# A change to a kernel

A Trainium2 kernel in Tile. Each change is traced through the code before it is run; then its result is given, and at the end why.

## The inputs

From the reference program:

~~~python
kernel_name = 'mk_seq_postln_d1_jaxref_r8_d99791'
_drawn_inputs = setup_inputs
def setup_inputs(seed: int=0):
    np.random.seed(seed)
    _w = jnp.asarray
    def _L0_attn_setup():
        import jax, jax.numpy as jnp
        import numpy as np
        D_MODEL = 128
        N_HEADS = 16
        HEAD_DIM = D_MODEL // N_HEADS
        SCALE = HEAD_DIM ** (-0.5)
        MIN_VAL = jnp.finfo(jnp.float32).min
        def _split_heads(y):
            B, T, _ = y.shape
            return y.reshape(B, T, N_HEADS, HEAD_DIM).transpose(0, 2, 1, 3)
        key = jax.random.key(seed)
        ks = jax.random.split(key, 7)
        B, T = (1, 256)
        s = D_MODEL ** (-0.5)
        return {'x': jax.random.normal(ks[0], (B, T, D_MODEL), dtype=jnp.float32), 'Wq': jax.random.normal(ks[1], (D_MODEL, D_MODEL), dtype=jnp.float32) * s, 'Wk1': jax.random.normal(ks[2], (D_MODEL, D_MODEL), dtype=jnp.float32) * s, 'Wk2': jax.random.normal(ks[3], (D_MODEL, D_MODEL), dtype=jnp.float32) * s, 'Wv': jax.random.normal(ks[4], (D_MODEL, D_MODEL), dtype=jnp.float32) * s, 'Wo': jax.random.normal(ks[5], (D_MODEL, D_MODEL), dtype=jnp.float32) * s, 'lambda_logit': jnp.zeros((N_HEADS,), dtype=jnp.float32)}
    _L0_attn_in = _L0_attn_setup()
    def _L0_ffn_setup():
        import jax, jax.numpy as jnp
        import numpy as np
        E = 8
        K = 2
        D = 128
        H = 4 * D
        EPS = 1e-05
        TEMP = 1.5
        key = jax.random.key(seed)
        ks = jax.random.split(key, 6)
        B, T = (2, 256)
        x = jax.random.normal(ks[0], (B, T, D), dtype=jnp.float32)
        gamma = jnp.ones((D,), dtype=jnp.float32)
        beta = jnp.zeros((D,), dtype=jnp.float32)
        router_w = jax.random.normal(ks[1], (E, D), dtype=jnp.float32) * 0.02
        W1 = jax.random.normal(ks[2], (E, D, H), dtype=jnp.float32) * 0.02
        W2 = jax.random.normal(ks[3], (E, H, D), dtype=jnp.float32) * 0.02
        return {'x': x, 'gamma': gamma, 'beta': beta, 'router_w': router_w, 'W1': W1, 'W2': W2}
    _L0_ffn_in = _L0_ffn_setup()
    _d = {'L0_attn_x': _L0_attn_in['x'], 'L0_attn_Wq': _L0_attn_in['Wq'], 'L0_attn_Wk1': _L0_attn_in['Wk1'], 'L0_attn_Wk2': _L0_attn_in['Wk2'], 'L0_attn_Wv': _L0_attn_in['Wv'], 'L0_attn_Wo': _L0_attn_in['Wo'], 'L0_attn_lambda_logit': _L0_attn_in['lambda_logit'], 'L0_ffn_gamma': _L0_ffn_in['gamma'], 'L0_ffn_beta': _L0_ffn_in['beta'], 'L0_ffn_router_w': _L0_ffn_in['router_w'], 'L0_ffn_W1': _L0_ffn_in['W1'], 'L0_ffn_W2': _L0_ffn_in['W2']}
    _x0 = _d['L0_attn_x']
    _d['L0_attn_x'] = jax.random.normal(jax.random.fold_in(jax.random.key(seed), 1), (8, 512, 128), dtype=_x0.dtype)
    del _x0
    return _d
def setup_inputs(seed=0):
    import zlib
    import numpy as np
    out = dict(_drawn_inputs(seed))
    spreads = {'L0_attn_lambda_logit': (0.0, 0.8), 'L0_ffn_gamma': (1.0, 0.6), 'L0_ffn_beta': (0.0, 0.8)}
    factors = {'L0_ffn_router_w': 8.0, 'L0_ffn_W1': 8.0, 'L0_ffn_W2': 8.0}
    for name, (base, spread) in spreads.items():
        noise = np.random.default_rng([zlib.crc32(name.encode()), seed]).standard_normal(out[name].shape)
        drawn = base * np.exp(spread * noise) if base else spread * noise
        out[name] = jnp.asarray(drawn.astype(out[name].dtype))
    for name, factor in factors.items():
        out[name] = (out[name] * factor).astype(out[name].dtype)
    return out
~~~

## The kernel

This version passes the check below.

~~~python
from collections import deque
from contextlib import ExitStack
import concourse.bass as bass
import concourse.tile as tile
from concourse import mybir
from concourse.masks import make_causal_mask, make_identity
from concourse._compat import with_exitstack
F32 = mybir.dt.float32
BF16 = mybir.dt.bfloat16
AF = mybir.ActivationFunctionType
ALU = mybir.AluOpType
AX = mybir.AxisListType
PSUM = bass.MemoryType.PSUM
@with_exitstack
def kernel_body(
    ctx: ExitStack,
    tc: tile.TileContext,
    x: bass.AP,
    wq: bass.AP,
    wk: bass.AP,
    wv: bass.AP,
    wo: bass.AP,
    lam: bass.AP,
    gamma: bass.AP,
    beta: bass.AP,
    rw: bass.AP,
    w1: bass.AP,
    w2: bass.AP,
    out: bass.AP,
):
    nc = tc.nc
    P = 128
    B, T, D = x.shape
    H = lam.shape[0]
    HD = D // H
    NP = H // 2
    NG = H // 4
    Q = 32
    NJ = T // Q
    JT = P // Q
    E, _, FF = w1.shape
    NT = T // P
    NB = B * NT
    NF = FF // P
    SCALE = float(HD) ** -0.5
    EPS = 1e-5
    TEMP = 1.5
    NEG = -1e30
    const = ctx.enter_context(tc.tile_pool(name="const", bufs=1))
    ident = const.tile([P, P], F32, name="ident")
    make_identity(nc, ident)
    identb = const.tile([P, P], BF16, name="identb")
    make_identity(nc, identb)
    maskb = const.tile([P, P], BF16, name="maskb")
    make_causal_mask(nc, maskb, NEG)
    nhalf = const.tile([P, NT], F32, name="nhalf")
    nc.gpsimd.memset(nhalf, -0.5)
    rank = const.tile([P, NT, E], F32, name="rank")
    for e in range(E):
        nc.gpsimd.memset(rank[:, :, e : e + 1], float(E - e))
    gam = const.tile([P, 1], F32, name="gam")
    bet = const.tile([P, 1], F32, name="bet")
    rw_sb = const.tile([P, E], F32, name="rw_sb")
    w1_sb = const.tile([P, E, FF], F32, name="w1_sb")
    w2_sb = const.tile([P, E, NF, D], F32, name="w2_sb")
    lg = const.tile([P, NB, E], F32, name="lg")
    wd = const.tile([P, NB, E], F32, name="wd")
    def rstd_of(pool, mv, n, tag):
        ve = pool.tile([P, n], F32, tag=f"{tag}_ve", name=f"{tag}_ve")
        nc.vector.tensor_scalar(ve, mv[:, :, 1], EPS, None, ALU.add)
        rs = pool.tile([P, n], F32, tag=f"{tag}_rs", name=f"{tag}_rs")
        nc.gpsimd.tensor_tensor(rs, ve, nhalf[:, :n], ALU.pow)
        return rs
    def stats_of(pool, src, mv, tag):
        st = pool.tile([P, 6], F32, tag=f"{tag}_st", name=f"{tag}_st")
        nc.vector.bn_stats(st, src)
        nc.vector.bn_aggr(mv, st)
    with ExitStack() as actx:
        aw = actx.enter_context(tc.tile_pool(name="aw", bufs=1))
        xp = actx.enter_context(tc.tile_pool(name="xp", bufs=2))
        qkp = actx.enter_context(tc.tile_pool(name="qkp", bufs=2))
        ep = actx.enter_context(tc.tile_pool(name="ep", bufs=3))
        ap_ = actx.enter_context(tc.tile_pool(name="ap", bufs=2))
        tp = actx.enter_context(tc.tile_pool(name="tp", bufs=2))
        op = actx.enter_context(tc.tile_pool(name="op", bufs=1))
        sp = actx.enter_context(tc.tile_pool(name="sp", bufs=4))
        bp = actx.enter_context(tc.tile_pool(name="bp", bufs=3))
        ps_s = actx.enter_context(tc.tile_pool(name="ps_s", bufs=2, space=PSUM))
        ps_t = actx.enter_context(tc.tile_pool(name="ps_t", bufs=1, space=PSUM))
        ps_o = actx.enter_context(tc.tile_pool(name="ps_o", bufs=1, space=PSUM))
        ps_m = actx.enter_context(tc.tile_pool(name="ps_m", bufs=2, space=PSUM))
        rp = actx.enter_context(tc.tile_pool(name="rp", bufs=2))
        hp = actx.enter_context(tc.tile_pool(name="hp", bufs=2))
        yp = actx.enter_context(tc.tile_pool(name="yp", bufs=2))
        stage = ep.tile([P, 2, NP, 128], F32, tag="et", name="stage")
        wqp = stage[:, 0].rearrange("p a (b c) -> p a b c", b=2)
        wkp = stage[:, 1].rearrange("p a (b s c) -> p a b s c", b=2, s=2)
        wq_sb = aw.tile([P, D], F32, name="wq_sb")
        wk_sb = aw.tile([P, 2, D], F32, name="wk_sb")
        wv_sb = aw.tile([P, D], F32, name="wv_sb")
        won = aw.tile([P, D], F32, name="won")
        wo_sb = aw.tile([P, 4, D], F32, name="wo_sb")
        nlam = aw.tile([P, NG], F32, name="nlam")
        hm = aw.tile([P, 4], F32, name="hm")
        hms = aw.tile([P, 4], F32, name="hms")
        hsel = aw.tile([P, 4, NG], F32, name="hsel")
        i4 = aw.tile([P, 4, Q], BF16, name="i4")
        mk = aw.tile([P, Q], BF16, name="mk")
        junk = aw.tile([P, T], F32, name="junk")
        xts = {}
        def load_x(b):
            xt = xp.tile([P, NT, D], F32, tag="xt", name=f"xt_{b}")
            nc.sync.dma_start(xt, x[b].rearrange("(c p) d -> p c d", p=P))
            xts[b] = xt
        load_x(0)
        nc.scalar.dma_start(wqp.rearrange("p a b c -> p a (b c)"), wq)
        nc.sync.dma_start(wkp.rearrange("p a b s c -> p a (b s c)"), wk)
        nc.scalar.dma_start(wv_sb, wv)
        for h in range(4):
            nc.scalar.dma_start(
                nlam[Q * h : Q * h + Q, :],
                lam.rearrange("(g h) -> h g", h=4)[h].partition_broadcast(Q),
            )
        for g in range(NG):
            nc.sync.dma_start(
                won[32 * g : 32 * g + 32, :],
                wo.rearrange("(j r) g e -> j r g e", r=32)[:, 0:HD, g, :],
            )
        nc.scalar.dma_start(gam, gamma.unsqueeze(1))
        nc.scalar.dma_start(bet, beta.unsqueeze(1))
        nc.scalar.dma_start(rw_sb, rw)
        nc.gpsimd.memset(hsel, 1.0)
        for low in (True, False):
            nc.gpsimd.affine_select(
                out=hsel,
                in_=hsel,
                pattern=[[-HD if low else HD, 4], [-32 if low else 32, NG]],
                compare_op=ALU.is_ge,
                fill=0.0,
                base=0 if low else HD - 1,
                channel_multiplier=1 if low else -1,
            )
        nc.vector.tensor_reduce(hm, hsel, AX.X, ALU.max)
        nc.vector.tensor_scalar_mul(hms, hm, SCALE)
        for g in range(NG):
            r = slice(32 * g, 32 * g + 32)
            nc.vector.tensor_copy(i4[r], identb[r, r].unsqueeze(1).to_broadcast([32, 4, Q]))
            nc.vector.tensor_copy(mk[r], maskb[r, r])
        nc.vector.tensor_copy(wq_sb.rearrange("p (a b d) -> p a b d", a=NP, b=2), wqp[:, :, :, 0:HD])
        for s in range(2):
            nc.vector.tensor_copy(
                wk_sb[:, s].rearrange("p (a b d) -> p a b d", a=NP, b=2), wkp[:, :, :, s, 0:HD]
            )
        nc.scalar.activation(nlam, nlam, AF.Sigmoid)
        nc.vector.tensor_scalar_mul(nlam, nlam, -1.0)
        for h in range(4):
            nc.vector.tensor_scalar_mul(wo_sb[:, h, :], won, hm[:, h : h + 1])
        qkv = {}
        kept = {}
        def kept_of(b):
            if b not in kept:
                kept[b] = (
                    rp.tile([P, NT, D], F32, tag="x1", name=f"x1_{b}"),
                    rp.tile([P, NT, P], F32, tag="xnT", name=f"xnT_{b}"),
                )
            return kept[b]
        def projection_tasks(b):
            xT = xp.tile([P, NT, P], F32, tag="xT", name=f"xT_{b}")
            qs = qkp.tile([P, T], F32, tag="qs", name=f"qs_{b}")
            qb = qkp.tile([P, NJ, 4, Q], F32, tag="qb", name=f"qb_{b}")
            kT = qkp.tile([P, 2, T], F32, tag="kT", name=f"kT_{b}")
            vt = qkp.tile([P, NT, D], F32, tag="vt", name=f"vt_{b}")
            qkv[b] = (qb, kT, vt)
            xTf = xT.rearrange("p c t -> p (c t)")
            def transpose_x():
                pm = ps_m.tile([P, NT, P], F32, tag="pm", name=f"pmx_{b}")
                for c in range(NT):
                    nc.tensor.transpose(pm[:, c, :], xts[b][:, c, :], ident)
                nc.vector.tensor_copy(xT, pm)
            def project_q():
                pm = ps_m.tile([P, T], F32, tag="pm", name=f"pmq_{b}")
                nc.tensor.matmul(pm, lhsT=wq_sb, rhs=xTf, start=True, stop=True)
                nc.vector.tensor_copy(qs, pm)
                for h in range(4):
                    nc.gpsimd.tensor_scalar(
                        qb[:, :, h, :],
                        qs.rearrange("p (j q) -> p j q", q=Q),
                        hms[:, h : h + 1],
                        1.0,
                        ALU.mult,
                        ALU.mult,
                    )
            def project_k(s):
                pm = ps_m.tile([P, T], F32, tag="pm", name=f"pmk_{b}_{s}")
                nc.tensor.matmul(pm, lhsT=wk_sb[:, s, :], rhs=xTf, start=True, stop=True)
                nc.scalar.copy(kT[:, s, :], pm)
            def project_v():
                pm = ps_m.tile([P, NT, D], F32, tag="pm", name=f"pmv_{b}")
                for c in range(NT):
                    nc.tensor.matmul(pm[:, c, :], lhsT=xT[:, c, :], rhs=wv_sb, start=True, stop=True)
                nc.vector.tensor_copy(vt, pm)
            return [transpose_x, project_q, lambda: project_k(0), lambda: project_k(1), project_v]
        class Unit:
            def __init__(self, b, j, blk):
                self.b, self.j, self.blk = b, j, blk
                self.L = (j + 1) * Q
                self.n = -(-self.L // P)
                self.i, self.jj = j // JT, j % JT
                self.early = self.L <= T // 2
                self.slots = [(gp, None) for gp in range(2)] if self.early else [
                    (gp, s) for gp in range(2) for s in range(2)
                ]
                self.pieces = [(0, 1), (2, 3)] if self.early else [(g,) for g in range(NG)]
                self.nm = sp.tile([P, NG, 2], F32, tag="nm", name=f"nm_{b}_{j}")
                self.et = ep.tile([P, NG, 2, T], F32, tag="et", name=f"et_{b}_{j}")
                self.at = self.aT = self.c2 = None
            def scores(self, slot):
                gp, s = slot
                qb, kT, _ = qkv[self.b]
                L, j = self.L, self.j
                sc = ps_s.tile([P, 2, T], F32, tag="sc", name=f"sc_{self.b}_{j}_{gp}_{s}")
                for si in range(2) if s is None else (s,):
                    lo = 0 if s is not None else si * (T // 2)
                    for gi in range(2):
                        r = slice(32 * (2 * gp + gi), 32 * (2 * gp + gi) + 32)
                        nc.tensor.matmul(
                            sc[:, gi, lo : lo + L],
                            lhsT=qb[r, j].rearrange("p h q -> p (h q)"),
                            rhs=kT[r, si, :L],
                            start=True,
                            stop=False,
                        )
                    for gi in range(2):
                        r = slice(32 * (2 * gp + gi), 32 * (2 * gp + gi) + 32)
                        nc.tensor.matmul(
                            sc[:, gi, lo + L - Q : lo + L],
                            lhsT=i4[r].rearrange("p h q -> p (h q)"),
                            rhs=mk[r],
                            start=False,
                            stop=True,
                        )
                return sc
            def maxima(self, slot, sc):
                gp, s = slot
                g = slice(2 * gp, 2 * gp + 2)
                if s is None:
                    nc.vector.tensor_reduce(
                        self.nm[:, g, :],
                        sc.rearrange("p g (s l) -> p g s l", s=2)[:, :, :, : self.L],
                        AX.X,
                        ALU.max,
                        negate=True,
                    )
                else:
                    nc.vector.tensor_reduce(
                        self.nm[:, g, s], sc[:, :, : self.L], AX.X, ALU.max, negate=True
                    )
            def exps(self, slot, sc):
                gp, s = slot
                for gi in range(2):
                    g = 2 * gp + gi
                    for si in range(2) if s is None else (s,):
                        lo = 0 if s is not None else si * (T // 2)
                        nc.scalar.activation(
                            self.et[:, g, si, : self.L],
                            sc[:, gi, lo : lo + self.L],
                            AF.Exp,
                            bias=self.nm[:, g, si : si + 1],
                            accum_out=self.blk["sums"][:, si, self.jj, g : g + 1],
                        )
            def ratios(self):
                sums, jj = self.blk["sums"], self.jj
                r2 = sp.tile([P, NG], F32, tag="r2", name=f"r2_{self.b}_{self.j}")
                nc.vector.reciprocal(r2, sums[:, 1, jj, :])
                c1 = sp.tile([P, NG], F32, tag="c1", name=f"c1_{self.b}_{self.j}")
                nc.vector.tensor_mul(c1, sums[:, 0, jj, :], nlam)
                self.c2 = sp.tile([P, NG], F32, tag="c2", name=f"c2_{self.b}_{self.j}")
                nc.vector.tensor_mul(self.c2, c1, r2)
            def combine(self, piece):
                if self.at is None:
                    self.ratios()
                    self.at = ap_.tile([P, NG, T], F32, tag="at", name=f"at_{self.b}_{self.j}")
                L = self.L
                for g in piece:
                    nc.vector.scalar_tensor_tensor(
                        self.at[:, g, :L],
                        self.et[:, g, 1, :L],
                        self.c2[:, g : g + 1],
                        self.et[:, g, 0, :L],
                        ALU.mult,
                        ALU.add,
                    )
                if piece[-1] == 1:
                    nc.vector.tensor_reduce(
                        self.blk["den"][:, self.jj, 0:2],
                        self.at[:, 0:2, :L],
                        AX.X,
                        ALU.add,
                        apply_absolute_value=True,
                    )
            def magnitudes(self, piece):
                for g in piece:
                    if g >= 2:
                        nc.scalar.activation(
                            junk[:, : self.L],
                            self.at[:, g, : self.L],
                            AF.Abs,
                            accum_out=self.blk["den"][:, self.jj, g : g + 1],
                        )
            def widths(self):
                return [min(P, self.L - P * kb) for kb in range(self.n)]
            def transposes(self, piece):
                pt = ps_t.tile([P, 4, P], F32, tag="pt", name=f"pt_{self.b}_{self.j}_{piece[0]}")
                for x_, g in enumerate(piece):
                    for kb, kw in enumerate(self.widths()):
                        nc.tensor.transpose(
                            pt[:kw, x_ * self.n + kb, :],
                            self.at[:, g, kb * P : kb * P + kw],
                            ident,
                        )
                return pt
            def evacuate(self, piece, pt):
                if self.aT is None:
                    self.aT = tp.tile(
                        [P, NG, NT, P], F32, tag="aT", name=f"aT_{self.b}_{self.j}"
                    )
                n, w = self.n, self.widths()
                g = slice(piece[0], piece[-1] + 1)
                src = pt[:, : len(piece) * n, :].rearrange("p (g n) q -> p g n q", n=n)
                full = n if w[-1] == P else n - 1
                if full:
                    nc.scalar.copy(self.aT[:, g, :full, :], src[:, :, :full, :])
                if full < n:
                    nc.scalar.copy(self.aT[: w[-1], g, full, :], src[: w[-1], :, full, :])
            def times_v(self):
                vt = qkv[self.b][2]
                if "po" not in self.blk:
                    self.blk["po"] = ps_o.tile([P, JT, P], F32, tag="po", name=f"po_{self.b}_{self.i}")
                for kb, kw in enumerate(self.widths()):
                    for g in range(NG):
                        nc.tensor.matmul(
                            self.blk["po"][32 * g : 32 * g + 32, self.jj, :],
                            lhsT=vt[:kw, kb, 32 * g : 32 * g + 32],
                            rhs=self.aT[:kw, g, kb, :],
                            start=(kb == 0),
                            stop=(kb == self.n - 1),
                        )
        def block_tasks(b, i, blk):
            n = b * NT + i
            s = {}
            x1, xnT = kept_of(b)
            def reciprocals():
                s["oraw"] = op.tile([P, JT, P], F32, tag="oraw", name=f"oraw_{n}")
                nc.scalar.copy(s["oraw"], blk["po"])
                dg = bp.tile([P, JT, NG], F32, tag="dg", name=f"dg_{n}")
                nc.vector.scalar_tensor_tensor(
                    dg, blk["sums"][:, 0], 1e-6, blk["den"], ALU.mult, ALU.max
                )
                rd = bp.tile([P, JT, NG], F32, tag="rd", name=f"rd_{n}")
                nc.vector.reciprocal(rd, dg)
                s["rexp"] = op.tile([P, JT, NG, 32], F32, tag="rexp", name=f"rexp_{n}")
                nc.gpsimd.tensor_copy(s["rexp"], rd.unsqueeze(3).to_broadcast([P, JT, NG, 32]))
            def normalise():
                pm = ps_m.tile([P, JT, P], F32, tag="pm", name=f"pmr_{n}")
                for jj in range(JT):
                    nc.tensor.transpose(
                        pm[:, jj, :], s["rexp"][:, jj].rearrange("p g r -> p (g r)"), ident
                    )
                s["on"] = op.tile([P, 4, JT, Q], F32, tag="on", name=f"on_{n}")
                nc.vector.tensor_mul(
                    s["on"].rearrange("p h j q -> p j h q"),
                    s["oraw"].rearrange("p j (h q) -> p j h q", q=Q),
                    pm.rearrange("p j (h q) -> p j h q", q=Q),
                )
            def project_out():
                pm = ps_m.tile([P, D], F32, tag="pm", name=f"pmo_{n}")
                for h in range(4):
                    nc.tensor.matmul(
                        pm,
                        lhsT=s["on"][:, h].rearrange("p j q -> p (j q)"),
                        rhs=wo_sb[:, h, :],
                        start=(h == 0),
                        stop=(h == 3),
                    )
                xa = bp.tile([P, D], F32, tag="xa", name=f"xa_{n}")
                nc.vector.tensor_add(xa, pm, xts[b][:, i, :])
                mv = bp.tile([P, 1, 2], F32, tag="mv1", name=f"mv1_{n}")
                stats_of(bp, xa, mv[:, 0, :], "l1")
                s["xa"], s["mv"], s["rs"] = xa, mv, rstd_of(bp, mv, 1, "l1")
            def first_norm():
                nc.vector.tensor_scalar(
                    x1[:, i, :], s["xa"], s["mv"][:, 0, 0:1], s["rs"], ALU.subtract, ALU.mult
                )
                mv = bp.tile([P, 1, 2], F32, tag="mv2", name=f"mv2_{n}")
                stats_of(bp, x1[:, i, :], mv[:, 0, :], "l2")
                s["mv2"], s["rs2"] = mv, rstd_of(bp, mv, 1, "l2")
            def second_norm():
                xh = bp.tile([P, D], F32, tag="xh", name=f"xh_{n}")
                nc.vector.tensor_scalar(
                    xh, x1[:, i, :], s["mv2"][:, 0, 0:1], s["rs2"], ALU.subtract, ALU.mult
                )
                pm = ps_m.tile([P, P], F32, tag="pm", name=f"pmn_{n}")
                nc.tensor.transpose(pm, xh, ident)
                nc.vector.tensor_scalar(xnT[:, i, :], pm, gam, bet, ALU.mult, ALU.add)
            def logits():
                pm = ps_m.tile([P, E], F32, tag="pm", name=f"pml_{n}")
                nc.tensor.matmul(pm, lhsT=xnT[:, i, :], rhs=rw_sb, start=True, stop=True)
                nc.vector.tensor_copy(lg[:, n, :], pm)
            return [reciprocals, normalise, project_out, first_norm, second_norm, logits]
        def router(n0, nn):
            sl = slice(n0, n0 + nn)
            shape = [P, nn, E]
            def small(tag):
                return bp.tile([P, NT], F32, tag=f"r_{tag}", name=f"r_{tag}_{n0}")[:, :nn]
            def wide(tag):
                return bp.tile([P, NT, E], F32, tag=f"r_{tag}", name=f"r_{tag}_{n0}")[:, :nn]
            def bc(t):
                return t.unsqueeze(2).to_broadcast(shape)
            def top(eq, tag):
                score, r, oh = wide(f"score{tag}"), small(f"rank{tag}"), wide(f"oh{tag}")
                nc.vector.tensor_mul(score, eq, rank[:, :nn])
                nc.vector.tensor_reduce(r, score, AX.X, ALU.max)
                nc.vector.tensor_tensor(oh, score, bc(r), ALU.is_equal)
                return oh
            m1, d1 = small("m1"), wide("d1")
            nc.vector.tensor_reduce(m1, lg[:, sl, :], AX.X, ALU.max)
            nc.vector.tensor_sub(d1, lg[:, sl, :], bc(m1))
            ex, sm, rc, pr = wide("ex"), small("sm"), small("rc"), wide("pr")
            nc.scalar.activation(ex, d1, AF.Exp, scale=1.0 / TEMP)
            nc.vector.tensor_reduce(sm, ex, AX.X, ALU.add)
            nc.vector.reciprocal(rc, sm)
            nc.vector.tensor_mul(pr, ex, bc(rc))
            eq1 = wide("eq1")
            nc.vector.tensor_single_scalar(eq1, d1, 0.0, ALU.is_equal)
            oh1 = top(eq1, "1")
            d2, m2, eq2 = wide("d2"), small("m2"), wide("eq2")
            nc.vector.scalar_tensor_tensor(d2, oh1, NEG, d1, ALU.mult, ALU.add)
            nc.vector.tensor_reduce(m2, d2, AX.X, ALU.max)
            nc.vector.tensor_tensor(eq2, d2, bc(m2), ALU.is_equal)
            oh2 = top(eq2, "2")
            both = wide("both")
            nc.vector.tensor_add(both, oh1, oh2)
            nc.vector.scalar_tensor_tensor(wd[:, sl, :], both, 0.5, pr, ALU.mult, ALU.mult)
        def expert_tasks(b, c0):
            CN = 2
            x1, xnT = kept_of(b)
            cs = slice(c0, c0 + CN)
            toks = xnT[:, cs, :].rearrange("p c t -> p (c t)")
            w = CN * P
            t = {}
            def hidden(e, half):
                if half == 0:
                    t["hT", e] = hp.tile([P, NF, w], F32, tag="hT", name=f"hT_{b}_{c0}_{e}")
                pz = ps_m.tile([P, NF // 2, w], F32, tag="pm", name=f"pz_{b}_{c0}_{e}_{half}")
                for k in range(NF // 2):
                    f = half * (NF // 2) + k
                    nc.tensor.matmul(
                        pz[:, k, :], lhsT=w1_sb[:, e, f * P : (f + 1) * P], rhs=toks, start=True, stop=True
                    )
                fs = slice(half * (NF // 2), (half + 1) * (NF // 2))
                th = hp.tile([P, NF // 2, w], F32, tag="th", name=f"th_{b}_{c0}_{e}_{half}")
                nc.scalar.activation(th, pz, AF.Tanh, scale=0.5)
                nc.vector.scalar_tensor_tensor(
                    t["hT", e][:, fs, :], th, 1.0, pz, ALU.add, ALU.mult
                )
            def outputs(e):
                if e == 0:
                    t["acc"] = yp.tile([P, CN, D], F32, tag="acc", name=f"acc_{b}_{c0}")
                    nc.gpsimd.tensor_scalar(t["acc"], x1[:, cs, :], 2.0, None, ALU.mult)
                acc, hT = t["acc"], t["hT", e]
                py = ps_m.tile([P, CN, D], F32, tag="pm", name=f"py_{b}_{c0}_{e}")
                for c in range(CN):
                    for f in range(NF):
                        nc.tensor.matmul(
                            py[:, c, :],
                            lhsT=hT[:, f, c * P : (c + 1) * P],
                            rhs=w2_sb[:, e, f, :],
                            start=(f == 0),
                            stop=(f == NF - 1),
                        )
                for c in range(CN):
                    n = b * NT + c0 + c
                    nc.vector.scalar_tensor_tensor(
                        acc[:, c, :], py[:, c, :], wd[:, n, e : e + 1], acc[:, c, :], ALU.mult, ALU.add
                    )
            def last_norm():
                acc = t["acc"]
                mv = yp.tile([P, CN, 2], F32, tag="mv3", name=f"mv3_{b}_{c0}")
                for c in range(CN):
                    stats_of(yp, acc[:, c, :], mv[:, c, :], "l3")
                t["mv"], t["rs"] = mv, rstd_of(yp, mv, CN, "l3")
            def store():
                ot = yp.tile([P, CN, D], F32, tag="ot", name=f"ot_{b}_{c0}")
                for c in range(CN):
                    nc.vector.tensor_scalar(
                        ot[:, c, :],
                        t["acc"][:, c, :],
                        t["mv"][:, c, 0:1],
                        t["rs"][:, c : c + 1],
                        ALU.subtract,
                        ALU.mult,
                    )
                nc.sync.dma_start(out[b].rearrange("(c p) d -> p c d", p=P)[:, cs, :], ot)
            tasks = [lambda: hidden(0, 0), lambda: hidden(0, 1)]
            for e in range(E):
                if e + 1 < E:
                    tasks.append(lambda e=e: hidden(e + 1, 0))
                    tasks.append(lambda e=e: hidden(e + 1, 1))
                tasks.append(lambda e=e: outputs(e))
            return tasks + [last_norm, store]
        for task in projection_tasks(0):
            task()
        misc, experts = deque(), deque()
        to_combine, to_transpose, to_evacuate, to_multiply = deque(), deque(), deque(), deque()
        def route(b, c0, cn):
            router(b * NT + c0, cn)
            for c in range(c0, c0 + cn, 2):
                experts.extend(expert_tasks(b, c))
        def after_blocks(u):
            u.times_v()
            if u.jj == JT - 1:
                tasks = block_tasks(u.b, u.i, u.blk)
                tasks[0]()
                misc.extend(tasks[1:])
                if u.i == NT - 1 or (u.b == B - 1 and u.i == 1):
                    c0 = 2 if u.b == B - 1 and u.i == NT - 1 else 0
                    misc.append(lambda: route(u.b, c0, u.i + 1 - c0))
        steps = 2 * (3 * E + 2) / (2 * NG * Q * NJ * (NJ + 1) / 2)
        due = 0.0
        def round_of(u=None, slot=None, left=1):
            nonlocal due
            sc = u.scores(slot) if u else None
            for _ in range(len(to_multiply)):
                after_blocks(to_multiply.popleft())
            for _ in range(len(to_evacuate)):
                v, piece, pt = to_evacuate.popleft()
                v.evacuate(piece, pt)
                v.magnitudes(piece)
                if piece[-1] == NG - 1:
                    to_multiply.append(v)
            for _ in range(len(to_transpose)):
                v, piece = to_transpose.popleft()
                to_evacuate.append((v, piece, v.transposes(piece)))
            if u:
                u.maxima(slot, sc)
            for _ in range(-(-len(to_combine) // left)):
                v, piece = to_combine.popleft()
                v.combine(piece)
                to_transpose.append((v, piece))
            if u:
                u.exps(slot, sc)
            if misc:
                misc.popleft()()
            if u:
                width = 2 * u.L * (2 if slot[1] is None else 1)
                due += width * steps * (1.15 if u.b < B - 1 else 1.6)
            else:
                due += 2
            while due >= 1 and experts:
                experts.popleft()()
                due -= 1
            due = min(due, 2.0)
        with tc.manual_schedule(
            engines={mybir.EngineType.PE, mybir.EngineType.DVE, mybir.EngineType.Activation}
        ):
            for b in range(B):
                if b == 0:
                    for e in range(E):
                        nc.sync.dma_start(w1_sb[:, e, :], w1[e])
                        nc.sync.dma_start(w2_sb[:, e], w2[e].rearrange("(c p) d -> p c d", p=P))
                for j in range(NJ):
                    if j % JT == 0:
                        blk = {
                            "sums": bp.tile([P, 2, JT, NG], F32, tag="sums", name=f"sums_{b}_{j}"),
                            "den": bp.tile([P, JT, NG], F32, tag="den", name=f"den_{b}_{j}"),
                        }
                    if b + 1 < B and j == 6:
                        load_x(b + 1)
                    if b + 1 < B and j == 8:
                        misc.extend(projection_tasks(b + 1))
                    u = Unit(b, j, blk)
                    for k, slot in enumerate(u.slots):
                        round_of(u, slot, len(u.slots) - k)
                    to_combine.extend((u, piece) for piece in u.pieces)
            while to_combine or to_transpose or to_evacuate or to_multiply or misc or experts:
                round_of(left=2)
def kernel(**inputs):
    import numpy as _np
    import concourse.bacc as _bacc
    import concourse.tile as _tile
    from concourse import mybir as _mybir
    from concourse.bass_utils import run_bass_kernel_spmd as _run
    a = {k: _np.asarray(v) for k, v in inputs.items()}
    x = a["L0_attn_x"]
    B, T, D = x.shape
    H = a["L0_attn_lambda_logit"].shape[0]
    HD = D // H
    def columns(first, second):
        w = _np.zeros((D, H // 2, 2, 2, 32), x.dtype)
        for s, m in enumerate((first, second)):
            w[:, :, :, s, :HD] = m.T.reshape(D, H // 2, 2, HD)
        return w.reshape(D, H // 2, 128)
    wo = _np.zeros((4, 32, H // 4, D), x.dtype)
    wo[:, :HD] = a["L0_attn_Wo"].T.reshape(H // 4, 4, HD, D).transpose(1, 2, 0, 3)
    arrays = {
        "x": x,
        "wq": columns(a["L0_attn_Wq"], a["L0_attn_Wq"]),
        "wk": columns(a["L0_attn_Wk1"], a["L0_attn_Wk2"]),
        "wv": a["L0_attn_Wv"].T,
        "wo": wo.reshape(128, H // 4, D),
        "lam": a["L0_attn_lambda_logit"],
        "gamma": a["L0_ffn_gamma"],
        "beta": a["L0_ffn_beta"],
        "rw": a["L0_ffn_router_w"].T,
        "w1": a["L0_ffn_W1"],
        "w2": a["L0_ffn_W2"],
    }
    arrays = {f"in_{k}_dram": _np.ascontiguousarray(v) for k, v in arrays.items()}
    nc = _bacc.Bacc("TRN2", target_bir_lowering=False, num_devices=1)
    args = [
        nc.dram_tensor(k, v.shape, _mybir.dt.from_np(v.dtype), kind="ExternalInput").ap()
        for k, v in arrays.items()
    ]
    args.append(nc.dram_tensor("out_0_dram", (B, T, D), _mybir.dt.float32, kind="ExternalOutput").ap())
    with _tile.TileContext(nc) as tc:
        kernel_body(tc, *args)
    r = _run(nc, [arrays], core_ids=[0])
    return r.results[0]["out_0_dram"]
~~~

## The check

Each version is built for the chip and then run in the instruction-level simulator with its race detector on. The run must end, and the outputs must be finite and agree with the reference within bounds. A version can fail by a data race, a semaphore race, a deadlock, NaN or inf, wrong values, a read of memory that it has not written, or a refusal by the build. The simulator fills memory that was never written with NaN and refuses most reads of bytes that still belong to an earlier tile. Tile gives a tile its slot at its first write; tiles of one tag take their slots in the order in which the code first writes them, while other ready work may be reordered; a deadlock over slots is found when the kernel is built.

## Change 1, to the kernel above

~~~diff
--- before.py
+++ after.py
@@ -176,29 +176,31 @@
                 pm = ps_m.tile([P, NT, P], F32, tag="pm", name=f"pmx_{b}")
                 for c in range(NT):
                     nc.tensor.transpose(pm[:, c, :], xts[b][:, c, :], ident)
-                nc.vector.tensor_copy(xT, pm)
+                on_dve.append(lambda: nc.vector.tensor_copy(xT, pm))
             def project_q():
                 pm = ps_m.tile([P, T], F32, tag="pm", name=f"pmq_{b}")
                 nc.tensor.matmul(pm, lhsT=wq_sb, rhs=xTf, start=True, stop=True)
-                nc.vector.tensor_copy(qs, pm)
-                for h in range(4):
-                    nc.gpsimd.tensor_scalar(
-                        qb[:, :, h, :],
-                        qs.rearrange("p (j q) -> p j q", q=Q),
-                        hms[:, h : h + 1],
-                        1.0,
-                        ALU.mult,
-                        ALU.mult,
-                    )
+                def spread():
+                    nc.vector.tensor_copy(qs, pm)
+                    for h in range(4):
+                        nc.gpsimd.tensor_scalar(
+                            qb[:, :, h, :],
+                            qs.rearrange("p (j q) -> p j q", q=Q),
+                            hms[:, h : h + 1],
+                            1.0,
+                            ALU.mult,
+                            ALU.mult,
+                        )
+                on_dve.append(spread)
             def project_k(s):
                 pm = ps_m.tile([P, T], F32, tag="pm", name=f"pmk_{b}_{s}")
                 nc.tensor.matmul(pm, lhsT=wk_sb[:, s, :], rhs=xTf, start=True, stop=True)
-                nc.scalar.copy(kT[:, s, :], pm)
+                on_act.append(lambda: nc.scalar.copy(kT[:, s, :], pm))
             def project_v():
                 pm = ps_m.tile([P, NT, D], F32, tag="pm", name=f"pmv_{b}")
                 for c in range(NT):
                     nc.tensor.matmul(pm[:, c, :], lhsT=xT[:, c, :], rhs=wv_sb, start=True, stop=True)
-                nc.vector.tensor_copy(vt, pm)
+                on_dve.append(lambda: nc.vector.tensor_copy(vt, pm))
             return [transpose_x, project_q, lambda: project_k(0), lambda: project_k(1), project_v]
         class Unit:
             def __init__(self, b, j, blk):
@@ -367,10 +369,12 @@
                         pm[:, jj, :], s["rexp"][:, jj].rearrange("p g r -> p (g r)"), ident
                     )
                 s["on"] = op.tile([P, 4, JT, Q], F32, tag="on", name=f"on_{n}")
-                nc.vector.tensor_mul(
-                    s["on"].rearrange("p h j q -> p j h q"),
-                    s["oraw"].rearrange("p j (h q) -> p j h q", q=Q),
-                    pm.rearrange("p j (h q) -> p j h q", q=Q),
+                on_dve.append(
+                    lambda: nc.vector.tensor_mul(
+                        s["on"].rearrange("p h j q -> p j h q"),
+                        s["oraw"].rearrange("p j (h q) -> p j h q", q=Q),
+                        pm.rearrange("p j (h q) -> p j h q", q=Q),
+                    )
                 )
             def project_out():
                 pm = ps_m.tile([P, D], F32, tag="pm", name=f"pmo_{n}")
@@ -382,31 +386,40 @@
                         start=(h == 0),
                         stop=(h == 3),
                     )
-                xa = bp.tile([P, D], F32, tag="xa", name=f"xa_{n}")
-                nc.vector.tensor_add(xa, pm, xts[b][:, i, :])
-                mv = bp.tile([P, 1, 2], F32, tag="mv1", name=f"mv1_{n}")
-                stats_of(bp, xa, mv[:, 0, :], "l1")
-                s["xa"], s["mv"], s["rs"] = xa, mv, rstd_of(bp, mv, 1, "l1")
+                def residual():
+                    xa = bp.tile([P, D], F32, tag="xa", name=f"xa_{n}")
+                    nc.vector.tensor_add(xa, pm, xts[b][:, i, :])
+                    mv = bp.tile([P, 1, 2], F32, tag="mv1", name=f"mv1_{n}")
+                    stats_of(bp, xa, mv[:, 0, :], "l1")
+                    s["xa"], s["mv"], s["rs"] = xa, mv, rstd_of(bp, mv, 1, "l1")
+                on_dve.append(residual)
             def first_norm():
-                nc.vector.tensor_scalar(
-                    x1[:, i, :], s["xa"], s["mv"][:, 0, 0:1], s["rs"], ALU.subtract, ALU.mult
+                def norm():
+                    nc.vector.tensor_scalar(
+                        x1[:, i, :], s["xa"], s["mv"][:, 0, 0:1], s["rs"], ALU.subtract, ALU.mult
+                    )
+                    mv = bp.tile([P, 1, 2], F32, tag="mv2", name=f"mv2_{n}")
+                    stats_of(bp, x1[:, i, :], mv[:, 0, :], "l2")
+                    s["mv2"], s["rs2"] = mv, rstd_of(bp, mv, 1, "l2")
+                on_dve.append(norm)
+            def second_norm():
+                def norm():
+                    s["xh"] = bp.tile([P, D], F32, tag="xh", name=f"xh_{n}")
+                    nc.vector.tensor_scalar(
+                        s["xh"], x1[:, i, :], s["mv2"][:, 0, 0:1], s["rs2"], ALU.subtract, ALU.mult
+                    )
+                on_dve.append(norm)
+            def turn():
+                pm = ps_m.tile([P, P], F32, tag="pm", name=f"pmn_{n}")
+                nc.tensor.transpose(pm, s["xh"], ident)
+                on_dve.append(
+                    lambda: nc.vector.tensor_scalar(xnT[:, i, :], pm, gam, bet, ALU.mult, ALU.add)
                 )
-                mv = bp.tile([P, 1, 2], F32, tag="mv2", name=f"mv2_{n}")
-                stats_of(bp, x1[:, i, :], mv[:, 0, :], "l2")
-                s["mv2"], s["rs2"] = mv, rstd_of(bp, mv, 1, "l2")
-            def second_norm():
-                xh = bp.tile([P, D], F32, tag="xh", name=f"xh_{n}")
-                nc.vector.tensor_scalar(
-                    xh, x1[:, i, :], s["mv2"][:, 0, 0:1], s["rs2"], ALU.subtract, ALU.mult
-                )
-                pm = ps_m.tile([P, P], F32, tag="pm", name=f"pmn_{n}")
-                nc.tensor.transpose(pm, xh, ident)
-                nc.vector.tensor_scalar(xnT[:, i, :], pm, gam, bet, ALU.mult, ALU.add)
             def logits():
                 pm = ps_m.tile([P, E], F32, tag="pm", name=f"pml_{n}")
                 nc.tensor.matmul(pm, lhsT=xnT[:, i, :], rhs=rw_sb, start=True, stop=True)
-                nc.vector.tensor_copy(lg[:, n, :], pm)
-            return [reciprocals, normalise, project_out, first_norm, second_norm, logits]
+                on_dve.append(lambda: nc.vector.tensor_copy(lg[:, n, :], pm))
+            return [reciprocals, normalise, project_out, first_norm, second_norm, turn, logits]
         def router(n0, nn):
             sl = slice(n0, n0 + nn)
             shape = [P, nn, E]
@@ -459,9 +472,11 @@
                     )
                 fs = slice(half * (NF // 2), (half + 1) * (NF // 2))
                 th = hp.tile([P, NF // 2, w], F32, tag="th", name=f"th_{b}_{c0}_{e}_{half}")
-                nc.scalar.activation(th, pz, AF.Tanh, scale=0.5)
-                nc.vector.scalar_tensor_tensor(
-                    t["hT", e][:, fs, :], th, 1.0, pz, ALU.add, ALU.mult
+                on_act.append(lambda: nc.scalar.activation(th, pz, AF.Tanh, scale=0.5))
+                on_dve_late.append(
+                    lambda: nc.vector.scalar_tensor_tensor(
+                        t["hT", e][:, fs, :], th, 1.0, pz, ALU.add, ALU.mult
+                    )
                 )
             def outputs(e):
                 if e == 0:
@@ -478,18 +493,24 @@
                             start=(f == 0),
                             stop=(f == NF - 1),
                         )
-                for c in range(CN):
-                    n = b * NT + c0 + c
-                    nc.vector.scalar_tensor_tensor(
-                        acc[:, c, :], py[:, c, :], wd[:, n, e : e + 1], acc[:, c, :], ALU.mult, ALU.add
-                    )
+                def weigh():
+                    for c in range(CN):
+                        n = b * NT + c0 + c
+                        nc.vector.scalar_tensor_tensor(
+                            acc[:, c, :], py[:, c, :], wd[:, n, e : e + 1], acc[:, c, :], ALU.mult, ALU.add
+                        )
+                on_dve.append(weigh)
             def last_norm():
+                on_dve.append(last_stats)
+            def last_stats():
                 acc = t["acc"]
                 mv = yp.tile([P, CN, 2], F32, tag="mv3", name=f"mv3_{b}_{c0}")
                 for c in range(CN):
                     stats_of(yp, acc[:, c, :], mv[:, c, :], "l3")
                 t["mv"], t["rs"] = mv, rstd_of(yp, mv, CN, "l3")
             def store():
+                on_dve.append(last_scale)
+            def last_scale():
                 ot = yp.tile([P, CN, D], F32, tag="ot", name=f"ot_{b}_{c0}")
                 for c in range(CN):
                     nc.vector.tensor_scalar(
@@ -508,8 +529,16 @@
                     tasks.append(lambda e=e: hidden(e + 1, 1))
                 tasks.append(lambda e=e: outputs(e))
             return tasks + [last_norm, store]
+        on_act, on_dve, on_dve_late = [], [], []
+        def run(steps):
+            now = list(steps)
+            steps.clear()
+            for step in now:
+                step()
         for task in projection_tasks(0):
             task()
+            run(on_dve)
+            run(on_act)
         misc, experts = deque(), deque()
         to_combine, to_transpose, to_evacuate, to_multiply = deque(), deque(), deque(), deque()
         def route(b, c0, cn):
@@ -527,47 +556,57 @@
                     misc.append(lambda: route(u.b, c0, u.i + 1 - c0))
         steps = 2 * (3 * E + 2) / (2 * NG * Q * NJ * (NJ + 1) / 2)
         due = 0.0
-        def round_of(u=None, slot=None, left=1):
+        def round_of(now=None, ahead=None):
             nonlocal due
-            sc = u.scores(slot) if u else None
             for _ in range(len(to_multiply)):
                 after_blocks(to_multiply.popleft())
+            if ahead:
+                ahead["sc"] = ahead["u"].scores(ahead["slot"])
             for _ in range(len(to_evacuate)):
                 v, piece, pt = to_evacuate.popleft()
                 v.evacuate(piece, pt)
                 v.magnitudes(piece)
                 if piece[-1] == NG - 1:
                     to_multiply.append(v)
+            run(on_act)
+            if now:
+                now["u"].maxima(now["slot"], now["sc"])
             for _ in range(len(to_transpose)):
                 v, piece = to_transpose.popleft()
                 to_evacuate.append((v, piece, v.transposes(piece)))
-            if u:
-                u.maxima(slot, sc)
+            run(on_dve)
+            left = now["left"] if now else 2
             for _ in range(-(-len(to_combine) // left)):
                 v, piece = to_combine.popleft()
                 v.combine(piece)
                 to_transpose.append((v, piece))
-            if u:
-                u.exps(slot, sc)
+            if now:
+                now["u"].exps(now["slot"], now["sc"])
+                if now["left"] == 1:
+                    to_combine.extend((now["u"], piece) for piece in now["u"].pieces)
+            run(on_dve_late)
+            room = 2
             if misc:
                 misc.popleft()()
-            if u:
-                width = 2 * u.L * (2 if slot[1] is None else 1)
-                due += width * steps * (1.15 if u.b < B - 1 else 1.6)
+                room = 1
+            if now:
+                width = 2 * now["u"].L * (2 if now["slot"][1] is None else 1)
+                due += width * steps * (1.15 if now["u"].b < B - 1 else 1.6)
             else:
                 due += 2
-            while due >= 1 and experts:
+            while due >= 1 and experts and room:
                 experts.popleft()()
                 due -= 1
-            due = min(due, 2.0)
+                room -= 1
+            due = min(due, 4.0)
         with tc.manual_schedule(
             engines={mybir.EngineType.PE, mybir.EngineType.DVE, mybir.EngineType.Activation}
         ):
+            for e in range(E):
+                nc.sync.dma_start(w1_sb[:, e, :], w1[e])
+                nc.sync.dma_start(w2_sb[:, e], w2[e].rearrange("(c p) d -> p c d", p=P))
+            last = None
             for b in range(B):
-                if b == 0:
-                    for e in range(E):
-                        nc.sync.dma_start(w1_sb[:, e, :], w1[e])
-                        nc.sync.dma_start(w2_sb[:, e], w2[e].rearrange("(c p) d -> p c d", p=P))
                 for j in range(NJ):
                     if j % JT == 0:
                         blk = {
@@ -580,10 +619,18 @@
                         misc.extend(projection_tasks(b + 1))
                     u = Unit(b, j, blk)
                     for k, slot in enumerate(u.slots):
-                        round_of(u, slot, len(u.slots) - k)
-                    to_combine.extend((u, piece) for piece in u.pieces)
-            while to_combine or to_transpose or to_evacuate or to_multiply or misc or experts:
-                round_of(left=2)
+                        ahead = {"u": u, "slot": slot, "left": len(u.slots) - k}
+                        if last is None:
+                            ahead["sc"] = u.scores(slot)
+                        else:
+                            round_of(last, ahead)
+                        last = ahead
+            round_of(last)
+            while (
+                to_combine or to_transpose or to_evacuate or to_multiply
+                or misc or experts or on_act or on_dve or on_dve_late
+            ):
+                round_of()
 def kernel(**inputs):
     import numpy as _np
     import concourse.bacc as _bacc
~~~

### Trace

1. Hunks in order.
- Projections: the copies out of `pm` (`ps_m`, 2 slots) into `xT`, `qs`, `kT`, `vt` become closures on `on_dve` or `on_act`.
- Block tasks: DVE work after each `pm` is deferred; `second_norm` splits, `turn` is new, and `xh` moves into `s["xh"]`.
- Experts: tanh goes to `on_act`, the `hT` write to `on_dve_late`, and `weigh`, `last_stats`, `last_scale` to `on_dve`.
- New `run`; the prologue drains both lists after each task.
- `round_of(now, ahead)`: scores are one slot ahead (`ps_s`, 2 slots), `times_v` comes first, `room` limits tasks, and the `due` cap is 4.
- Driver: weight DMAs are hoisted, `last`/`ahead` chain the rounds, and the tail also waits for the lists.

2. Names and closures. `on_act, on_dve, on_dve_late = [], [], []` stands before the first call of any task. Each closure captures `pm`, `th`, `pz`, `py`, `e` from its own function call, so none is rebound by a later loop trip. `run` copies and clears before executing. `last_stats` exists when `last_norm` is called. Engines and operands of the moved instructions are unchanged.

3. Can a third `pm` be written before the reader of the first has been issued? A round ends with either one misc plus one expert, or two experts, by `room = 2`, `room = 1` and `while due >= 1 and experts and room`. Each task takes at most one `pm`. The next round executes `run(on_act)`, `run(on_dve)` and `run(on_dve_late)` before its own tasks. `reciprocals`, called early from `after_blocks`, takes none. Two slots therefore suffice, and readers precede the next writers in program order.

4. Producers before readers within the misc chain. Normalise in round r puts the `on` write on `on_dve`; it runs in r+1, before `project_out` at the end of r+1. The same spacing holds for `residual`→`norm`, `s["xh"]`→`turn`, `xnT`→`logits` and `lg`→`route`, since only one misc task runs per round. The Python keys `s["xa"]`, `s["mv"]`, `s["xh"]` are therefore set in time.

5. Experts can run two per round, so does `outputs(e)` meet an unwritten `hT`? Order: h(0,0), h(0,1), h(1,0), h(1,1), o(0). o(0) is three tasks after h(0,1), hence in a later round. At the end come h(7,1), o(6), o(7): the first and the third cannot share a round with room 2, and `run(on_dve_late)` precedes o(7). o(7), `last_norm` and `store` append in order, so `weigh` precedes `last_stats`, which precedes `last_scale`. `th` has 2 slots and at most two are made per round, both read by `on_dve_late` before the next tanh. The `hT` of e+2 is written after o(e) was issued.

6. Look-ahead scores. In one round `ahead["sc"]` takes the second `sc` slot while `now["sc"]` is still to be read. The previous holder of that second slot had its `exps` in the round before. Each `sc` is 4 KiB, two banks; 4 + 1 + 1 + 2 = 8 banks, as before. `et` (3 slots) and `nm` (4) are first written at `exps` and `maxima`, not at the earlier `Unit` call.

7. `pt` has one slot: can two pieces be transposed in one round? Rounds in a batch are numbered 0 to 47 (j=0..7 two each, j=8..15 four each). Unit 15 enters `to_combine` at round 47 with four pieces. Round 0' has `left` 2, so two are combined; round 1' transposes p0 and p1. p1 on PE waits for `evacuate` p0, issued on ACT in round 2'.

8. Does ACT reach that evacuation without PE work behind p1? ACT in 1' has unit 14's last `evacuate` and `magnitudes` (transposed in 0'), `on_act` (banks filled in 0') and `exps`, whose scores were issued in 0' and whose `maxima` depend on nothing later. In 2' the evacuation precedes `on_act`. The danger is `oraw` from `after_blocks`, which comes first in a round and would read `po` written behind p1. Unit 14 enters at 43, is combined 44–47, evacuated by 1' and multiplied in 2'; its jj is 2, so `if u.jj == JT - 1` is false and no ACT copy is issued. Unit 15 is multiplied in 4'. p3 in 2' waits for evacuation of p2 in 3', where `to_multiply` is empty. No cycle. The tail, with two pieces in its first round, repeats this pattern.

9. Middle trips of misc against `op` (one slot). Block 3 arrives in round 4', and its six tasks plus `route` fill 4–10. Block 0 arrives at 12 (tasks 12–17). Projections, queued near 15, run 18–22. Block 1 arrives at 20 (tasks 23–28), block 2 at 38. Each `normalise` has run before the next `oraw`. The projections of b+1 end near 23, well before scores of (b+1, 0) in round 47.

10. Do throttled experts hold `x1`/`xnT` (two slots) until batch b+2 needs them? `steps` is 52/34816. At factor 1.15 a round of j=15 adds 1.76 and of j=8 about 1.0. From round 10 of b+1, room and `due` permit about 50 of the 52 tasks by round 47. The last `xnT` reader is task 48, the last `x1` reader task 31. `x1` of b+2 is first written near round 15, `xnT` later still. The few left tasks are issued by then. The factor 1.6 only speeds the last batch.

11. Other slots. `at` (2): unit 1 of the next batch writes in 4', after unit 15's transposes (2') and magnitudes (3'). `aT` and `po`: the `oraw` copy is issued right after the last `times_v`. `xt` of b-1 is last read by `residual` near round 6, and its slot is refilled by `load_x` after about round 11.

12. PSUM accumulation. The deferred readers get whole finished tiles; no group is split, and `start` flags are unchanged. The Trainium skill's PSUM page says `first_mm` clears bits and not data, so a later group in the bank does not spoil finished columns. The tail condition includes all three lists, so no closure is left over.

13. Weighing: nothing found that fails. The riskiest access is the third `pm` write after deferral, closed by `room` together with the three `run` calls before the tasks; next is the double `pt` at a batch boundary, closed by unit 14's jj of 2. The forecast is a pass, with residual doubt over slot waits.

Verdict before the run: it passes the check (chance of passing: 85 in 100).

### Result

The version passed the check. It also gave the right result on a Trainium2 chip.

## Why change 1 passed

A near version deadlocked:

~~~text
DeadlockException: Deadlock detected!
Tile xt_5_7510 (needed by I-7511, InstDMACopy from kernel.py::113) is waiting for a slot of tag 'xt' of pool 'xp' (bufs=2); all of that tag's slots are held by xt_3_3836, xt_4_5673.
Tile acc_2_2_7300 (needed by I-7301, InstTensorScalarPtr from kernel.py::484) is waiting for a slot of tag 'acc' of pool 'yp' (bufs=2); all of that tag's slots are held by acc_1_2_5117, acc_2_0_6296.
Tile xnT_3_5712 (needed by I-5978, InstTensorScalarPtr from kernel.py::416) is waiting for a slot of tag 'xnT' of pool 'rp' (bufs=2); all of that tag's slots are held by xnT_1_2040, xnT_2_3875.
[cut]
~~~

From that version to this one:

~~~diff
--- before.py
+++ after.py
@@ -586,15 +586,18 @@
                     to_combine.extend((now["u"], piece) for piece in now["u"].pieces)
             run(on_dve_late)
+            room = 2
             if misc:
                 misc.popleft()()
+                room = 1
             if now:
                 width = 2 * now["u"].L * (2 if now["slot"][1] is None else 1)
                 due += width * steps * (1.15 if now["u"].b < B - 1 else 1.6)
             else:
-                due += 1
-            if due >= 1 and experts:
+                due += 2
+            while due >= 1 and experts and room:
                 experts.popleft()()
                 due -= 1
-            due = min(due, 2.0)
+                room -= 1
+            due = min(due, 4.0)
         with tc.manual_schedule(
             engines={mybir.EngineType.PE, mybir.EngineType.DVE, mybir.EngineType.Activation}
~~~

The version could most easily have broken where batch b+2's `turn` writes `xnT`. `rp` has two slots, so that write needs every expert reader of batch b issued first.

Each batch queues 2 × 26 = 52 expert tasks but has 16 + 32 = 48 rounds. The near version ran at most one task per round, with `due` capped at 2.0, so it fell behind. By hand count, about 99 tasks precede the round in which DVE first writes `xnT_3`; batch 1's last `xnT` reader, `hidden(7, 1)` of its second half, is the 100th. The message agrees: `xnT_3` waits while `xnT_1` and `xnT_2` hold both slots, and `acc_1_2` is unfinished. Likely cycle: PE's `logits` waits for DVE's `xnT_3` write, which waits for that later PE matmul. The `xt` and `acc` waits look like consequences.

`room = 2` and `while due >= 1 and experts and room` allow 48 + 18 = 66 tasks, since 30 rounds carry a misc task. `due` earns 52 × 1.15 = 59.8, and the cap of 4.0 keeps credit. `room = 1` still limits `pm` to two per round.

The deciding rule, from the check's statement of Tile and the message: a write cannot wait for a slot whose last reader stands, on an in-order engine, behind an instruction that needs that write. A reader issued later on another engine is harmless when nothing ahead of it waits for the write, as with `pt` in step 7.

The trace in hindsight. Step 10 decided it: about 50 of 52 tasks by round 47 recounts exactly, as do readers 48 and 31, 1.76 and 1.0. Steps 3 and 5 also hold: `room` keeps to two `pm`, and `o(7)` falls at least a round after `h(7,1)`. Step 13 ranked `pm` and `pt` above the pace of the experts, though the near version's deadlock shows the pace was the thin margin. The pass settles the leftover doubt over slot waits, and the chip result confirms the output there.

To carry over. When in-order engines take queued tasks at a fixed rate per round, count tasks per batch against rounds per batch. Check that a slot's last reader is issued before the next write that needs the slot, or that nothing ahead of that reader on its in-order engine waits for the write.
